# A change to a kernel

A Trainium2 kernel in raw Bass. Each change is traced through the code before it is run; then its result is given, and at the end why.

## The inputs

From the reference program:

~~~python
kernel_name = 'mk_cond_seq_d1_seqx_r4_0da689'
~~~

The reference program's inputs, by name, type and shape:

~~~text
x: float32 [16, 256, 256]
condB_t: float32 [16]
L0_cond_W1: float32 [128, 512]
L0_cond_b1: float32 [512]
L0_cond_W2: float32 [512, 512]
L0_cond_b2: float32 [512]
L0_cond_Wsc: float32 [512, 256]
L0_cond_bsc: float32 [256]
L0_cond_Wsh: float32 [512, 256]
L0_cond_bsh: float32 [256]
L0_cond_gamma: float32 [256, 256]
L0_cond_beta: float32 [256, 256]
L0_cond_W_in: float32 [256, 256]
L0_cond_b_in: float32 [256]
L0_cond_W_out: float32 [256, 256]
L0_cond_b_out: float32 [256]
~~~

## The kernel

This version passes the check below.

~~~python
from contextlib import ExitStack
import math
import numpy as np
import concourse.bass as bass
from concourse import mybir
F32 = mybir.dt.float32
BF16 = mybir.dt.bfloat16
ALU = mybir.AluOpType
ACT = mybir.ActivationFunctionType
AX = mybir.AxisListType
P = 128
B, S, D = 16, 256, 256
E = 128
H = 4 * E
C = D // P
KH = H // P
BP = 2
NP = B // BP
EPS = 1e-5
assert C == 2
GROUPS = ((0, 1), (1, 2), (2, 3), (3, 5), (5, NP))
CHAIN_OF_STEP = {0: 2, 1: 3, 3: 4}
N_WARM = 26
WARM_BETWEEN = 2
TURN_1 = 6.25
TURN_2 = 17.0 / 512.0
TURN_3 = 2.0 * math.pi - TURN_1 - TURN_2
ROUND = 1.5 * 2.0 ** 23
PI_BELOW = 3.1415925
COL_B1, COL_B2, COL_BSC, COL_BSH, COL_BIN, COL_BOUT = 0, KH, 2 * KH, 2 * KH + C, 2 * KH + 2 * C, 2 * KH + 3 * C
N_BIAS = 2 * KH + 4 * C
COL_FREQ, COL_TURNS, COL_PHASE = 0, 1, 2
def build(nc, x, t, w1, w2, wsc, wsh, biases, gamma, beta, w_in, w_out, enc, out):
    with ExitStack() as ctx:
        def sb(name, shape, dt=F32):
            return ctx.enter_context(nc.sbuf_tensor(name, shape, dt))
        def sem(name):
            return ctx.enter_context(nc.semaphore(name))
        x_sb = sb("x_sb", [P, NP, C, BP, S])
        act1 = sb("act1", [P, NP, C, BP, S])
        act2 = sb("act2", [P, 2, C, BP, S])
        o_sb = sb("o_sb", [P, 2, C, BP, S])
        squares = sb("squares", [P, S], BF16)
        w1_sb = sb("w1_sb", [P, H])
        w2_sb = sb("w2_sb", [P, KH, H])
        wss_sb = sb("wss_sb", [P, KH, 2, D])
        win_sb = sb("win_sb", [P, C, D])
        wout_sb = sb("wout_sb", [P, C, D])
        gamma_sb = sb("gamma_sb", [P, C, S])
        beta_sb = sb("beta_sb", [P, C, S])
        bias_sb = sb("bias_sb", [P, N_BIAS])
        enc_sb = sb("enc_sb", [P, 3])
        t_sb = sb("t_sb", [P, B])
        mean_w = sb("mean_w", [P, P])
        wsum = sb("wsum", [P, C])
        wmean = sb("wmean", [P, C])
        minus_half = sb("minus_half", [P, B])
        zeros = sb("zeros", [P, 512], BF16)
        angle = sb("angle", [P, B])
        turns = sb("turns", [P, B])
        h0 = sb("h0", [P, B])
        h1 = sb("h1", [P, KH, B])
        h2 = sb("h2", [P, KH, B])
        cond = sb("cond", [P, 2, C, B])
        mean_b = sb("mean_b", [P, 1])
        b_in_c = sb("b_in_c", [P, C])
        bn = sb("bn", [P, B, 6])
        part = sb("part", [P, B, 2])
        dev = sb("dev", [P, B])
        dev2 = sb("dev2", [P, B])
        neg_m1 = sb("neg_m1", [P, B])
        var1 = sb("var1", [P, B])
        rstd1 = sb("rstd1", [P, B])
        rowsum = sb("rowsum", [P, NP, C, BP])
        shift2 = sb("shift2", [P, NP, C, BP])
        wrow = sb("wrow", [P, NP, C, BP])
        wrow_sum = sb("wrow_sum", [P, NP, BP])
        sumsq = sb("sumsq", [P, NP, C, BP])
        sumsq_sum = sb("sumsq_sum", [P, NP, BP])
        var2 = sb("var2", [P, NP, BP])
        rstd2 = sb("rstd2", [P, NP, BP])
        big = [ctx.enter_context(nc.psum_tensor(f"big{i}", [P, C, BP * S], F32)) for i in range(3)]
        stat1 = ctx.enter_context(nc.psum_tensor("stat1", [P, 512], F32))
        stat2 = ctx.enter_context(nc.psum_tensor("stat2", [P, 512], F32))
        t_in, enc_in, w1_in, bias_in, w2_in = sem("t_in"), sem("enc_in"), sem("w1_in"), sem("bias_in"), sem("w2_in")
        wsc_in, wsh_in, win_in, wout_in = sem("wsc_in"), sem("wsh_in"), sem("win_in"), sem("wout_in")
        gamma_in, beta_in = sem("gamma_in"), sem("beta_in")
        x_in = [sem(f"x_in{p}") for p in range(NP)]
        out_done = [[sem(f"out_done{i}_{c}") for c in range(C)] for i in range(2)]
        enc_step = sem("enc_step")
        zeros_set, consts_set = sem("zeros_set"), sem("consts_set")
        h0_ready, h1_mm, h1_ready = sem("h0_ready"), sem("h1_mm"), sem("h1_ready")
        h2_mm, h2_ready, cond_mm, cond_ready = sem("h2_mm"), sem("h2_ready"), sem("cond_mm"), sem("cond_ready")
        wsum_ready, wmean_ready = sem("wsum_ready"), sem("wmean_ready")
        mean_b_mm, mean_b_ready, b_in_c_ready = sem("mean_b_mm"), sem("mean_b_ready"), sem("b_in_c_ready")
        bn_done, part_ready = sem("bn_done"), sem("part_ready")
        mean1_mm, dev_ready, dev2_ready = sem("mean1_mm"), sem("dev_ready"), sem("dev2_ready")
        negm1_ready, var1_mm, var1_ready = sem("negm1_ready"), sem("var1_mm"), sem("var1_ready")
        rstd1_ready, centred, scaled, z1_ready = sem("rstd1_ready"), sem("centred"), sem("scaled"), sem("z1_ready")
        scaled_first, z1_first_ready = sem("scaled_first"), sem("z1_first_ready")
        act1_ready, mean2_mm, y_mm = sem("act1_ready"), sem("mean2_mm"), sem("y_mm")
        wrow_ready, wrow_sum_ready, sumsq_sum_ready = sem("wrow_ready"), sem("wrow_sum_ready"), sem("sumsq_sum_ready")
        shift2_ready, squared, var2_mm, var2_ready = sem("shift2_ready"), sem("squared"), sem("var2_mm"), sem("var2_ready")
        rstd2_ready, weighted, z2_ready, act2_ready = sem("rstd2_ready"), sem("weighted"), sem("z2_ready"), sem("act2_ready")
        o_mm, o_ready = sem("o_mm"), sem("o_ready")
        def bias_col(col, k=0):
            return bias_sb[:, col + k:col + k + 1]
        def pool_batches(p):
            return p if p < 2 else BP * p - 2
        def y_slot(p):
            return big[(0 if p == 0 else 2 * p - 1) % 3]
        def o_slot(p):
            return big[(2 * p + 2 if p < NP - 1 else 2 * p + 1) % 3]
        def y_wait_free(pe, p):
            if p == 2:
                pe.wait_ge(weighted, C * BP)
            elif p > 2:
                pe.wait_ge(o_ready, C * (p - 2))
        def o_wait_free(pe, p):
            if p < NP - 1:
                if p > 0:
                    pe.wait_ge(weighted, C * BP * (p + 1))
            else:
                pe.wait_ge(o_ready, C * (NP - 2))
        block = ctx.enter_context(nc.Block())
        @block.sync
        def _(sp):
            def load_x(p):
                sp.dma_start(x_sb[:, p], x[p]).then_inc(x_in[p], 16)
            sp.dma_start(t_sb[:], t.rearrange("(a b) -> a b", a=1).to_broadcast([P, B])).then_inc(t_in, 16)
            sp.dma_start(enc_sb[:], enc).then_inc(enc_in, 16)
            sp.dma_start(bias_sb[:], biases).then_inc(bias_in, 16)
            sp.dma_start(w1_sb[:], w1).then_inc(w1_in, 16)
            sp.dma_start(w2_sb[:], w2.rearrange("(k p) n -> p k n", p=P)).then_inc(w2_in, 16)
            load_x(0)
            sp.dma_start(wss_sb[:, :, 0, :], wsc.rearrange("(k p) n -> p k n", p=P)).then_inc(wsc_in, 16)
            sp.dma_start(wss_sb[:, :, 1, :], wsh.rearrange("(k p) n -> p k n", p=P)).then_inc(wsh_in, 16)
            sp.dma_start(gamma_sb[:], gamma).then_inc(gamma_in, 16)
            sp.dma_start(beta_sb[:], beta).then_inc(beta_in, 16)
            load_x(1)
            sp.dma_start(win_sb[:], w_in.rearrange("(k p) n -> p k n", p=P)).then_inc(win_in, 16)
            load_x(2)
            load_x(3)
            sp.dma_start(wout_sb[:], w_out.rearrange("(k p) n -> p k n", p=P)).then_inc(wout_in, 16)
            for p in range(4, NP):
                load_x(p)
            for p in range(NP):
                for c in range(C):
                    sp.wait_ge(o_ready, C * p + c + 1)
                    sp.dma_start(out[p, :, c], o_sb[:, p % 2, c]).then_inc(out_done[p % 2][c], 16)
            for slot in out_done:
                for done in slot:
                    sp.wait_ge(done, 16 * (NP // 2))
        @block.gpsimd
        def _(pool):
            nc.gpsimd.memset(minus_half[:], -0.5)
            nc.gpsimd.memset(mean_w[:], 1.0 / P).then_inc(consts_set, 1)
            pool.wait_ge(consts_set, 1)
            def layer1_rstd(g):
                lo, hi = BP * GROUPS[g][0], BP * GROUPS[g][1]
                pool.wait_ge(var1_ready, g + 1)
                nc.gpsimd.tensor_tensor(rstd1[:, lo:hi], var1[:, lo:hi], minus_half[:, lo:hi], ALU.pow).then_inc(rstd1_ready, 1)
            def layer1_input(p, batches=range(BP)):
                if p == 0:
                    pool.wait_ge(gamma_in, 16)
                    pool.wait_ge(beta_in, 16)
                for b in batches:
                    pool.wait_ge(centred, BP * p + b + 1)
                    nc.gpsimd.tensor_tensor(act1[:, p, :, b], act1[:, p, :, b], gamma_sb[:], ALU.mult).then_inc(scaled, 1)
                for b in batches:
                    pool.wait_ge(scaled, pool_batches(p) + batches.index(b) + 1)
                    nc.gpsimd.tensor_tensor(act1[:, p, :, b], act1[:, p, :, b], beta_sb[:], ALU.add).then_inc(z1_ready, 1)
            def layer2_rstd(p):
                pool.wait_ge(var2_ready, p + 1)
                nc.gpsimd.tensor_tensor(rstd2[:, p], var2[:, p], minus_half[:, 0:BP], ALU.pow).then_inc(rstd2_ready, 1)
            layer1_rstd(0)
            layer1_input(0, range(1, BP))
            layer1_rstd(1)
            layer1_input(1, range(1, BP))
            for p in range(NP):
                if CHAIN_OF_STEP.get(p):
                    layer1_rstd(CHAIN_OF_STEP[p])
                layer2_rstd(p)
                if p + 2 < NP:
                    layer1_input(p + 2)
        @block.scalar
        def _(act):
            nc.scalar.preload_act_table_set("silu_and_others")
            act.wait_ge(enc_step, 8)
            nc.scalar.activation(h0[:], angle[:], ACT.Sin).then_inc(h0_ready, 1)
            act.wait_ge(h1_mm, 1)
            act.wait_ge(bias_in, 16)
            for k in range(KH):
                nc.scalar.activation(h1[:, k], big[0][:, 0, k * B:(k + 1) * B], ACT.Silu,
                                     bias=bias_col(COL_B1, k)).then_inc(h1_ready, 1)
            def modulated_silu(buf, p, b, c, **kw):
                i = BP * p + b
                return nc.scalar.activation(buf[:, c, b], buf[:, c, b], ACT.Silu, bias=cond[:, 1, c, i:i + 1],
                                            scale=cond[:, 0, c, i:i + 1], **kw)
            def activate1(p):
                act.wait_ge(z1_ready, pool_batches(p + 1))
                if p < 2:
                    act.wait_ge(z1_first_ready, p + 1)
                for c in range(C):
                    for b in range(BP):
                        modulated_silu(act1[:, p], p, b, c,
                                       accum_out=rowsum[:, p, c, b:b + 1]).then_inc(act1_ready, 1)
            def square2(p):
                act.wait_ge(shift2_ready, p + 1)
                for c in range(C):
                    act.wait_ge(y_mm, C * p + c + 1)
                    for b in range(BP):
                        if C * BP * p + BP * c + b:
                            act.wait_ge(squared, C * BP * p + BP * c + b)
                        nc.scalar.activation(squares[:], y_slot(p)[:, c, b * S:(b + 1) * S], ACT.Square,
                                             bias=shift2[:, p, c, b:b + 1],
                                             accum_out=sumsq[:, p, c, b:b + 1]).then_inc(squared, 1)
            def activate2(p):
                for b in range(BP):
                    act.wait_ge(z2_ready, BP * p + b + 1)
                    for c in range(C):
                        modulated_silu(act2[:, p % 2], p, b, c).then_inc(act2_ready, 1)
            act.wait_ge(cond_ready, 1)
            activate1(0)
            for p in range(NP):
                if p > 0:
                    activate2(p - 1)
                square2(p)
                if p + 1 < NP:
                    activate1(p + 1)
            activate2(NP - 1)
        @block.vector
        def _(dve):
            nc.vector.memset(zeros[:], 0.0).then_inc(zeros_set, 1)
            dve.wait_ge(t_in, 16)
            dve.wait_ge(enc_in, 16)
            nc.vector.tensor_scalar(angle[:], t_sb[:], 5000.0, enc_sb[:, COL_FREQ:COL_FREQ + 1],
                                    ALU.mult, ALU.mult).then_inc(enc_step, 1)
            dve.wait_ge(enc_step, 1)
            nc.vector.tensor_scalar(turns[:], angle[:], 1.0 / (2.0 * math.pi), enc_sb[:, COL_TURNS:COL_TURNS + 1],
                                    ALU.mult, ALU.add).then_inc(enc_step, 1)
            dve.wait_ge(enc_step, 2)
            nc.vector.tensor_scalar(turns[:], turns[:], ROUND, -ROUND, ALU.add, ALU.add).then_inc(enc_step, 1)
            for n, part_of_turn in enumerate((TURN_1, TURN_2, TURN_3)):
                dve.wait_ge(enc_step, 3 + n)
                nc.vector.scalar_tensor_tensor(angle[:], turns[:], -part_of_turn, angle[:],
                                               ALU.mult, ALU.add).then_inc(enc_step, 1)
            dve.wait_ge(enc_step, 6)
            nc.vector.tensor_scalar(angle[:], angle[:], enc_sb[:, COL_PHASE:COL_PHASE + 1], PI_BELOW,
                                    ALU.add, ALU.min).then_inc(enc_step, 1)
            dve.wait_ge(enc_step, 7)
            nc.vector.tensor_scalar(angle[:], angle[:], -PI_BELOW, None, ALU.max).then_inc(enc_step, 1)
            def stats1(p):
                dve.wait_ge(x_in[p], 16)
                for b in range(BP * p, BP * (p + 1)):
                    nc.vector.bn_stats(bn[:, b], x_sb[:, p, :, b % BP]).then_inc(bn_done, 1)
                for b in range(BP * p, BP * (p + 1)):
                    dve.wait_ge(bn_done, b + 1)
                    nc.vector.bn_aggr(part[:, b], bn[:, b]).then_inc(part_ready, 1)
            def stats1_deviation(g):
                lo, hi = BP * GROUPS[g][0], BP * GROUPS[g][1]
                dve.wait_ge(mean1_mm, g + 1)
                nc.vector.tensor_tensor(dev[:, lo:hi], part[:, lo:hi, 0], stat1[:, lo:hi], ALU.subtract).then_inc(dev_ready, 1)
                nc.vector.tensor_scalar(neg_m1[:, lo:hi], stat1[:, lo:hi], -1.0, None, ALU.mult).then_inc(negm1_ready, 1)
                dve.wait_ge(dev_ready, g + 1)
                nc.vector.tensor_tensor(dev2[:, lo:hi], dev[:, lo:hi], dev[:, lo:hi], ALU.mult).then_inc(dev2_ready, 1)
            def stats1_variance(g):
                lo, hi = BP * GROUPS[g][0], BP * GROUPS[g][1]
                dve.wait_ge(var1_mm, g + 1)
                nc.vector.tensor_scalar(var1[:, lo:hi], stat1[:, lo:hi], EPS, None, ALU.add).then_inc(var1_ready, 1)
            def centre1(p):
                g = next(n for n, (lo, hi) in enumerate(GROUPS) if lo <= p < hi)
                dve.wait_ge(rstd1_ready, g + 1)
                dve.wait_ge(negm1_ready, g + 1)
                for b in range(BP):
                    i = BP * p + b
                    nc.vector.tensor_scalar(act1[:, p, :, b], x_sb[:, p, :, b], neg_m1[:, i:i + 1], rstd1[:, i:i + 1],
                                            ALU.add, ALU.mult).then_inc(centred, 1)
            def first_input(p):
                if p == 0:
                    dve.wait_ge(gamma_in, 16)
                    dve.wait_ge(beta_in, 16)
                dve.wait_ge(centred, BP * p + 1)
                nc.vector.tensor_tensor(act1[:, p, :, 0], act1[:, p, :, 0], gamma_sb[:], ALU.mult).then_inc(scaled_first, 1)
                dve.wait_ge(scaled_first, p + 1)
                nc.vector.tensor_tensor(act1[:, p, :, 0], act1[:, p, :, 0], beta_sb[:], ALU.add).then_inc(z1_first_ready, 1)
            def mean2_partial(p):
                dve.wait_ge(act1_ready, C * BP * (p + 1))
                nc.vector.tensor_tensor(wrow[:, p], rowsum[:, p], wmean[:].unsqueeze(2).to_broadcast([P, C, BP]),
                                        ALU.mult).then_inc(wrow_ready, 1)
                dve.wait_ge(wrow_ready, p + 1)
                nc.vector.tensor_tensor(wrow_sum[:, p], wrow[:, p, 0], wrow[:, p, 1], ALU.add).then_inc(wrow_sum_ready, 1)
            def mean_shift2(p):
                dve.wait_ge(mean2_mm, p + 1)
                nc.vector.tensor_tensor(shift2[:, p], b_in_c[:].unsqueeze(2).to_broadcast([P, C, BP]),
                                        stat2[:, 0:BP].unsqueeze(1).to_broadcast([P, C, BP]),
                                        ALU.subtract).then_inc(shift2_ready, 1)
            def variance2(p):
                dve.wait_ge(var2_mm, p + 1)
                nc.vector.tensor_scalar(var2[:, p], stat2[:, 0:BP], float(P) / (S * D), EPS,
                                        ALU.mult, ALU.add).then_inc(var2_ready, 1)
            def weight2(p):
                dve.wait_ge(squared, C * BP * (p + 1))
                nc.vector.tensor_tensor(sumsq_sum[:, p], sumsq[:, p, 0], sumsq[:, p, 1], ALU.add).then_inc(sumsq_sum_ready, 1)
                if p >= 2:
                    dve.wait_ge(o_mm, C * (p - 1))
                for c in range(C):
                    for b in range(BP):
                        nc.vector.scalar_tensor_tensor(act2[:, p % 2, c, b], y_slot(p)[:, c, b * S:(b + 1) * S],
                                                       shift2[:, p, c, b:b + 1], gamma_sb[:, c],
                                                       ALU.add, ALU.mult).then_inc(weighted, 1)
            def normalise2(p):
                dve.wait_ge(rstd2_ready, p + 1)
                dve.wait_ge(weighted, C * BP * (p + 1))
                for b in range(BP):
                    nc.vector.scalar_tensor_tensor(act2[:, p % 2, :, b], act2[:, p % 2, :, b], rstd2[:, p, b:b + 1],
                                                   beta_sb[:], ALU.mult, ALU.add).then_inc(z2_ready, 1)
            def finish(p):
                for c in range(C):
                    if p >= 2:
                        dve.wait_ge(out_done[p % 2][c], 16 * (p // 2))
                    dve.wait_ge(o_mm, C * p + c + 1)
                    nc.vector.scalar_tensor_tensor(o_sb[:, p % 2, c].rearrange("q b s -> q (b s)"), o_slot(p)[:, c],
                                                   bias_col(COL_BOUT, c),
                                                   x_sb[:, p, c].rearrange("q b s -> q (b s)"),
                                                   ALU.add, ALU.add).then_inc(o_ready, 1)
            stats1(0)
            stats1_deviation(0)
            stats1_variance(0)
            dve.wait_ge(bias_in, 16)
            dve.wait_ge(h2_mm, 1)
            nc.vector.tensor_tensor(h2[:], big[1][:, 0, 0:KH * B].rearrange("p (k b) -> p k b", k=KH),
                                    bias_sb[:, COL_B2:COL_B2 + KH].unsqueeze(2).to_broadcast([P, KH, B]),
                                    ALU.add).then_inc(h2_ready, 1)
            centre1(0)
            first_input(0)
            dve.wait_ge(cond_mm, 1)
            nc.vector.tensor_tensor(cond[:].rearrange("p a c b -> p (a c) b"),
                                    big[2][:, 0, 0:2 * C * B].rearrange("p (k b) -> p k b", k=2 * C),
                                    bias_sb[:, COL_BSC:COL_BSC + 2 * C].unsqueeze(2).to_broadcast([P, 2 * C, B]),
                                    ALU.add).then_inc(cond_ready, 1)
            stats1(1)
            stats1_deviation(1)
            dve.wait_ge(win_in, 16)
            nc.vector.tensor_reduce(wsum[:], win_sb[:], AX.X, ALU.add).then_inc(wsum_ready, 1)
            stats1_variance(1)
            dve.wait_ge(mean_b_mm, 1)
            nc.vector.tensor_scalar(mean_b[:], stat2[:, 0:1], 1.0 / C, None, ALU.mult).then_inc(mean_b_ready, 1)
            dve.wait_ge(wsum_ready, 1)
            nc.vector.tensor_scalar(wmean[:], wsum[:], float(P) / (S * D), None, ALU.mult).then_inc(wmean_ready, 1)
            dve.wait_ge(mean_b_ready, 1)
            nc.vector.tensor_scalar(b_in_c[:], bias_sb[:, COL_BIN:COL_BIN + C], mean_b[:, 0:1], None,
                                    ALU.subtract).then_inc(b_in_c_ready, 1)
            dve.wait_ge(wmean_ready, 1)
            dve.wait_ge(b_in_c_ready, 1)
            mean2_partial(0)
            mean_shift2(0)
            centre1(1)
            first_input(1)
            stats1(2)
            for p in range(NP):
                if p > 0:
                    mean2_partial(p)
                    mean_shift2(p)
                if CHAIN_OF_STEP.get(p):
                    stats1_deviation(CHAIN_OF_STEP[p])
                if p < 3:
                    stats1(2 * p + 3)
                if CHAIN_OF_STEP.get(p):
                    stats1_variance(CHAIN_OF_STEP[p])
                weight2(p)
                variance2(p)
                if p + 2 < NP:
                    centre1(p + 2)
                normalise2(p)
                if p < 2:
                    stats1(2 * p + 4)
                if p > 0:
                    finish(p - 1)
            finish(NP - 1)
        @block.tensor
        def _(pe):
            def warm(n):
                for _ in range(n):
                    nc.tensor.matmul(big[2][:, 1], zeros[:, 0:P], zeros[:], start=True, stop=True)
            def mean1(g):
                lo, hi = BP * GROUPS[g][0], BP * GROUPS[g][1]
                if g > 0:
                    pe.wait_ge(var1_ready, g)
                pe.wait_ge(part_ready, hi)
                nc.tensor.matmul(stat1[:, lo:hi], mean_w[:], part[:, lo:hi, 0], start=True, stop=True).then_inc(mean1_mm, 1)
            def variance1(g):
                lo, hi = BP * GROUPS[g][0], BP * GROUPS[g][1]
                pe.wait_ge(negm1_ready, g + 1)
                pe.wait_ge(dev2_ready, g + 1)
                nc.tensor.matmul(stat1[:, lo:hi], mean_w[:], part[:, lo:hi, 1], start=True, stop=False)
                nc.tensor.matmul(stat1[:, lo:hi], mean_w[:], dev2[:, lo:hi], start=False, stop=True).then_inc(var1_mm, 1)
            def product(acc, w, act_in, c, chunk_wait=None):
                for k in range(C):
                    if chunk_wait is not None:
                        chunk_wait(k)
                    mm = nc.tensor.matmul(acc[:, c], w[:, k, c * P:(c + 1) * P],
                                          act_in[:, k].rearrange("p b s -> p (b s)"),
                                          start=(k == 0), stop=(k == C - 1))
                return mm
            def layer1(p):
                y_wait_free(pe, p)
                if p == 0:
                    pe.wait_ge(win_in, 16)
                    pe.wait_ge(cond_ready, 1)
                if p == 0:
                    mean1(1)
                product(y_slot(p), win_sb, act1[:, p], 0,
                        lambda k: pe.wait_ge(act1_ready, C * BP * p + BP * (k + 1))).then_inc(y_mm, 1)
                if p == 0:
                    variance1(1)
                pe.wait_ge(wrow_sum_ready, p + 1)
                if p == 0:
                    pe.wait_ge(mean_b_ready, 1)
                else:
                    pe.wait_ge(var2_ready, p)
                nc.tensor.matmul(stat2[:, 0:BP], mean_w[:], wrow_sum[:, p], start=True, stop=True).then_inc(mean2_mm, 1)
                if CHAIN_OF_STEP.get(p):
                    mean1(CHAIN_OF_STEP[p])
                product(y_slot(p), win_sb, act1[:, p], 1).then_inc(y_mm, 1)
                if CHAIN_OF_STEP.get(p):
                    variance1(CHAIN_OF_STEP[p])
            def variance2(p):
                pe.wait_ge(shift2_ready, p + 1)
                pe.wait_ge(sumsq_sum_ready, p + 1)
                nc.tensor.matmul(stat2[:, 0:BP], mean_w[:], sumsq_sum[:, p], start=True, stop=True).then_inc(var2_mm, 1)
            def layer2(p, c):
                if c == 0:
                    o_wait_free(pe, p)
                    pe.wait_ge(act2_ready, C * BP * (p + 1))
                    if p == 0:
                        pe.wait_ge(wout_in, 16)
                product(o_slot(p), wout_sb, act2[:, p % 2], c).then_inc(o_mm, 1)
            pe.wait_ge(zeros_set, 1)
            warm(N_WARM)
            pe.wait_ge(h0_ready, 1)
            pe.wait_ge(w1_in, 16)
            for n in range(KH):
                mm = nc.tensor.matmul(big[0][:, 0, n * B:(n + 1) * B], w1_sb[:, n * P:(n + 1) * P], h0[:], start=True, stop=True)
            mm.then_inc(h1_mm, 1)
            warm(4)
            pe.wait_ge(h1_ready, KH)
            pe.wait_ge(w2_in, 16)
            pe.wait_ge(consts_set, 1)
            for n in range(KH):
                for k in range(KH):
                    mm = nc.tensor.matmul(big[1][:, 0, n * B:(n + 1) * B], w2_sb[:, k, n * P:(n + 1) * P], h1[:, k],
                                          start=(k == 0), stop=(k == KH - 1))
                warm(WARM_BETWEEN)
                if n == KH // 2:
                    mean1(0)
            mm.then_inc(h2_mm, 1)
            variance1(0)
            pe.wait_ge(bias_in, 16)
            for c in range(C):
                mm = nc.tensor.matmul(stat2[:, 0:1], mean_w[:], bias_col(COL_BIN, c), start=(c == 0), stop=(c == C - 1))
            mm.then_inc(mean_b_mm, 1)
            warm(2)
            pe.wait_ge(h2_ready, 1)
            pe.wait_ge(wsc_in, 16)
            pe.wait_ge(wsh_in, 16)
            for n in range(2 * C):
                for k in range(KH):
                    mm = nc.tensor.matmul(big[2][:, 0, n * B:(n + 1) * B], wss_sb[:, k, n // C, (n % C) * P:(n % C + 1) * P],
                                          h2[:, k], start=(k == 0), stop=(k == KH - 1))
                if n < 2 * C - 1:
                    warm(WARM_BETWEEN)
            mm.then_inc(cond_mm, 1)
            warm(8)
            for p in range(NP):
                layer1(p)
                if p > 0:
                    layer2(p - 1, 0)
                variance2(p)
                if p > 0:
                    layer2(p - 1, 1)
            layer2(NP - 1, 0)
            layer2(NP - 1, 1)
def kernel(x, condB_t, L0_cond_W1, L0_cond_b1, L0_cond_W2, L0_cond_b2, L0_cond_Wsc, L0_cond_bsc, L0_cond_Wsh,
           L0_cond_bsh, L0_cond_gamma, L0_cond_beta, L0_cond_W_in, L0_cond_b_in, L0_cond_W_out, L0_cond_b_out):
    import concourse.bacc as bacc
    from concourse.bass_utils import run_bass_kernel_spmd
    def cols(a):
        return np.asarray(a).reshape(-1, P).T
    def features_first(a):
        return np.ascontiguousarray(np.asarray(a).T.reshape(C, P, S).transpose(1, 0, 2))
    half = E // 2
    freqs = np.exp(np.arange(half, dtype=np.float32) * np.float32(-math.log(10000.0) / (half - 1)))
    enc = np.zeros((P, 3), np.float32)
    enc[:, COL_FREQ] = np.tile(freqs, 2)
    enc[half:, COL_TURNS] = 0.25
    enc[half:, COL_PHASE] = math.pi / 2
    arrays = {
        "x": np.ascontiguousarray(np.asarray(x).reshape(NP, BP, S, C, P).transpose(0, 4, 3, 1, 2)),
        "t": np.ascontiguousarray(condB_t),
        "w1": np.ascontiguousarray(L0_cond_W1),
        "w2": np.ascontiguousarray(L0_cond_W2),
        "wsc": np.ascontiguousarray(L0_cond_Wsc),
        "wsh": np.ascontiguousarray(L0_cond_Wsh),
        "biases": np.ascontiguousarray(np.concatenate(
            [cols(a) for a in (L0_cond_b1, L0_cond_b2, L0_cond_bsc, L0_cond_bsh, L0_cond_b_in, L0_cond_b_out)], axis=1)),
        "gamma": features_first(L0_cond_gamma),
        "beta": features_first(L0_cond_beta),
        "w_in": np.ascontiguousarray(L0_cond_W_in),
        "w_out": np.ascontiguousarray(L0_cond_W_out),
        "enc": enc,
    }
    nc = bacc.Bacc("TRN2", target_bir_lowering=False, num_devices=1)
    args = {n: nc.dram_tensor(f"{n}_dram", a.shape, mybir.dt.from_np(a.dtype), kind="ExternalInput").ap()
            for n, a in arrays.items()}
    out = nc.dram_tensor("out_dram", (NP, P, C, BP, S), F32, kind="ExternalOutput").ap()
    build(nc, out=out, **args)
    r = run_bass_kernel_spmd(nc, [{f"{n}_dram": a for n, a in arrays.items()}], core_ids=[0])
    got = r.results[0]["out_dram"]
    return np.ascontiguousarray(got.transpose(0, 3, 4, 2, 1)).reshape(B, S, D)
~~~

## The check

Each version is built for the chip and then run in the instruction-level simulator with its race detector on. The run must end, and the outputs must be finite and agree with the reference within bounds. A version can fail by a data race, a semaphore race, a deadlock, NaN or inf, wrong values, a read of memory that it has not written, or a refusal by the build. The simulator fills memory that was never written with NaN and refuses most reads of bytes that still belong to an earlier tile. The race detector takes semaphore waits and drains, with what follows from them, as order. Queue order serves between TensorE's matmuls and transposes, except in the row-tile case below; on another engine it does not order a compute instruction's write after an earlier compute instruction's read, whatever the distance. It also counts as data races, when nothing orders them, two engines on one PSUM bank and 32-partition quadrant, reads included; two matmuls from different row tiles of one tiling mode into one bank and quadrant; and two Pool instructions in which different Q7 cores both read or both write the same 16 partitions, the cores being counted from each operand's start partition. A wait on an engine's compute instruction covers its earlier compute instructions. Most reads of SBUF or PSUM bytes last written under another tensor's name are refused, padding included.

## Change 1, to the kernel above

~~~diff
--- before.py
+++ after.py
@@ -18,9 +18,15 @@
 NP = B // BP
 EPS = 1e-5
 assert C == 2
-GROUPS = ((0, 1), (1, 2), (2, 3), (3, 5), (5, NP))
-CHAIN_OF_STEP = {0: 2, 1: 3, 3: 4}
-N_WARM = 26
+GROUPS = ((0, 1), (1, 2), (2, 3), (3, 4), (4, 6), (6, NP))
+CHAIN_OF_STEP = {0: 2, 1: 3, 2: 4, 3: 5}
+N_WARM = 12
+STATS_OF_STEP = {0: (3,), 1: (4, 5), 2: (6, 7)}
+CENTRE_OF_STEP = {0: (2,), 1: (3,), 2: (4, 5), 3: (6,), 4: (7,)}
+SHARED = 3
+PRODUCTS = ["Y0", "Y1"] + [f"{layer}{p + 2 if layer == 'Y' else p}" for p in range(NP - 2) for layer in "YO"] + [f"O{NP - 2}", f"O{NP - 1}"]
+ACCUMULATORS = 3
+WARM_AFTER = 4
 WARM_BETWEEN = 2
 TURN_1 = 6.25
 TURN_2 = 17.0 / 512.0
@@ -38,8 +44,8 @@
             return ctx.enter_context(nc.semaphore(name))
         x_sb = sb("x_sb", [P, NP, C, BP, S])
         act1 = sb("act1", [P, NP, C, BP, S])
-        act2 = sb("act2", [P, 2, C, BP, S])
-        o_sb = sb("o_sb", [P, 2, C, BP, S])
+        act2 = sb("act2", [P, NP, C, BP, S])
+        o_sb = sb("o_sb", [P, NP, C, BP, S])
         squares = sb("squares", [P, S], BF16)
         w1_sb = sb("w1_sb", [P, H])
         w2_sb = sb("w2_sb", [P, KH, H])
@@ -79,14 +85,14 @@
         sumsq_sum = sb("sumsq_sum", [P, NP, BP])
         var2 = sb("var2", [P, NP, BP])
         rstd2 = sb("rstd2", [P, NP, BP])
-        big = [ctx.enter_context(nc.psum_tensor(f"big{i}", [P, C, BP * S], F32)) for i in range(3)]
+        big = [ctx.enter_context(nc.psum_tensor(f"big{i}", [P, C, BP * S], F32)) for i in range(ACCUMULATORS)]
         stat1 = ctx.enter_context(nc.psum_tensor("stat1", [P, 512], F32))
         stat2 = ctx.enter_context(nc.psum_tensor("stat2", [P, 512], F32))
         t_in, enc_in, w1_in, bias_in, w2_in = sem("t_in"), sem("enc_in"), sem("w1_in"), sem("bias_in"), sem("w2_in")
         wsc_in, wsh_in, win_in, wout_in = sem("wsc_in"), sem("wsh_in"), sem("win_in"), sem("wout_in")
         gamma_in, beta_in = sem("gamma_in"), sem("beta_in")
         x_in = [sem(f"x_in{p}") for p in range(NP)]
-        out_done = [[sem(f"out_done{i}_{c}") for c in range(C)] for i in range(2)]
+        out_done = sem("out_done")
         enc_step = sem("enc_step")
         zeros_set, consts_set = sem("zeros_set"), sem("consts_set")
         h0_ready, h1_mm, h1_ready = sem("h0_ready"), sem("h1_mm"), sem("h1_ready")
@@ -106,22 +112,20 @@
         def bias_col(col, k=0):
             return bias_sb[:, col + k:col + k + 1]
         def pool_batches(p):
-            return p if p < 2 else BP * p - 2
+            return BP * p - min(p, SHARED)
         def y_slot(p):
-            return big[(0 if p == 0 else 2 * p - 1) % 3]
+            return big[PRODUCTS.index(f"Y{p}") % ACCUMULATORS]
         def o_slot(p):
-            return big[(2 * p + 2 if p < NP - 1 else 2 * p + 1) % 3]
-        def y_wait_free(pe, p):
-            if p == 2:
-                pe.wait_ge(weighted, C * BP)
-            elif p > 2:
-                pe.wait_ge(o_ready, C * (p - 2))
-        def o_wait_free(pe, p):
-            if p < NP - 1:
-                if p > 0:
-                    pe.wait_ge(weighted, C * BP * (p + 1))
-            else:
-                pe.wait_ge(o_ready, C * (NP - 2))
+            return big[PRODUCTS.index(f"O{p}") % ACCUMULATORS]
+        def wait_accumulator(pe, name):
+            n = PRODUCTS.index(name)
+            if n >= ACCUMULATORS:
+                last = PRODUCTS[n - ACCUMULATORS]
+                q = int(last[1:])
+                if last[0] == "Y":
+                    pe.wait_ge(weighted, C * BP * (q + 1))
+                else:
+                    pe.wait_ge(o_ready, C * (q + 1))
         block = ctx.enter_context(nc.Block())
         @block.sync
         def _(sp):
@@ -135,9 +139,9 @@
             load_x(0)
             sp.dma_start(wss_sb[:, :, 0, :], wsc.rearrange("(k p) n -> p k n", p=P)).then_inc(wsc_in, 16)
             sp.dma_start(wss_sb[:, :, 1, :], wsh.rearrange("(k p) n -> p k n", p=P)).then_inc(wsh_in, 16)
+            load_x(1)
             sp.dma_start(gamma_sb[:], gamma).then_inc(gamma_in, 16)
             sp.dma_start(beta_sb[:], beta).then_inc(beta_in, 16)
-            load_x(1)
             sp.dma_start(win_sb[:], w_in.rearrange("(k p) n -> p k n", p=P)).then_inc(win_in, 16)
             load_x(2)
             load_x(3)
@@ -147,10 +151,8 @@
             for p in range(NP):
                 for c in range(C):
                     sp.wait_ge(o_ready, C * p + c + 1)
-                    sp.dma_start(out[p, :, c], o_sb[:, p % 2, c]).then_inc(out_done[p % 2][c], 16)
-            for slot in out_done:
-                for done in slot:
-                    sp.wait_ge(done, 16 * (NP // 2))
+                    sp.dma_start(out[p, :, c], o_sb[:, p, c]).then_inc(out_done, 16)
+            sp.wait_ge(out_done, 16 * C * NP)
         @block.gpsimd
         def _(pool):
             nc.gpsimd.memset(minus_half[:], -0.5)
@@ -178,11 +180,13 @@
             layer1_rstd(1)
             layer1_input(1, range(1, BP))
             for p in range(NP):
+                if p > 0:
+                    layer2_rstd(p - 1)
                 if CHAIN_OF_STEP.get(p):
                     layer1_rstd(CHAIN_OF_STEP[p])
-                layer2_rstd(p)
                 if p + 2 < NP:
-                    layer1_input(p + 2)
+                    layer1_input(p + 2, range(1 if p + 2 < SHARED else 0, BP))
+            layer2_rstd(NP - 1)
         @block.scalar
         def _(act):
             nc.scalar.preload_act_table_set("silu_and_others")
@@ -199,7 +203,7 @@
                                             scale=cond[:, 0, c, i:i + 1], **kw)
             def activate1(p):
                 act.wait_ge(z1_ready, pool_batches(p + 1))
-                if p < 2:
+                if p < SHARED:
                     act.wait_ge(z1_first_ready, p + 1)
                 for c in range(C):
                     for b in range(BP):
@@ -219,15 +223,18 @@
                 for b in range(BP):
                     act.wait_ge(z2_ready, BP * p + b + 1)
                     for c in range(C):
-                        modulated_silu(act2[:, p % 2], p, b, c).then_inc(act2_ready, 1)
+                        modulated_silu(act2[:, p], p, b, c).then_inc(act2_ready, 1)
             act.wait_ge(cond_ready, 1)
             activate1(0)
+            activate1(1)
             for p in range(NP):
-                if p > 0:
+                if p >= SHARED:
                     activate2(p - 1)
                 square2(p)
-                if p + 1 < NP:
-                    activate1(p + 1)
+                if 0 < p < SHARED:
+                    activate2(p - 1)
+                if p + 2 < NP:
+                    activate1(p + 2)
             activate2(NP - 1)
         @block.vector
         def _(dve):
@@ -302,81 +309,82 @@
             def weight2(p):
                 dve.wait_ge(squared, C * BP * (p + 1))
                 nc.vector.tensor_tensor(sumsq_sum[:, p], sumsq[:, p, 0], sumsq[:, p, 1], ALU.add).then_inc(sumsq_sum_ready, 1)
-                if p >= 2:
-                    dve.wait_ge(o_mm, C * (p - 1))
                 for c in range(C):
                     for b in range(BP):
-                        nc.vector.scalar_tensor_tensor(act2[:, p % 2, c, b], y_slot(p)[:, c, b * S:(b + 1) * S],
+                        nc.vector.scalar_tensor_tensor(act2[:, p, c, b], y_slot(p)[:, c, b * S:(b + 1) * S],
                                                        shift2[:, p, c, b:b + 1], gamma_sb[:, c],
                                                        ALU.add, ALU.mult).then_inc(weighted, 1)
             def normalise2(p):
                 dve.wait_ge(rstd2_ready, p + 1)
                 dve.wait_ge(weighted, C * BP * (p + 1))
                 for b in range(BP):
-                    nc.vector.scalar_tensor_tensor(act2[:, p % 2, :, b], act2[:, p % 2, :, b], rstd2[:, p, b:b + 1],
+                    nc.vector.scalar_tensor_tensor(act2[:, p, :, b], act2[:, p, :, b], rstd2[:, p, b:b + 1],
                                                    beta_sb[:], ALU.mult, ALU.add).then_inc(z2_ready, 1)
             def finish(p):
                 for c in range(C):
-                    if p >= 2:
-                        dve.wait_ge(out_done[p % 2][c], 16 * (p // 2))
                     dve.wait_ge(o_mm, C * p + c + 1)
-                    nc.vector.scalar_tensor_tensor(o_sb[:, p % 2, c].rearrange("q b s -> q (b s)"), o_slot(p)[:, c],
+                    nc.vector.scalar_tensor_tensor(o_sb[:, p, c].rearrange("q b s -> q (b s)"), o_slot(p)[:, c],
                                                    bias_col(COL_BOUT, c),
                                                    x_sb[:, p, c].rearrange("q b s -> q (b s)"),
                                                    ALU.add, ALU.add).then_inc(o_ready, 1)
             stats1(0)
             stats1_deviation(0)
-            stats1_variance(0)
             dve.wait_ge(bias_in, 16)
             dve.wait_ge(h2_mm, 1)
             nc.vector.tensor_tensor(h2[:], big[1][:, 0, 0:KH * B].rearrange("p (k b) -> p k b", k=KH),
                                     bias_sb[:, COL_B2:COL_B2 + KH].unsqueeze(2).to_broadcast([P, KH, B]),
                                     ALU.add).then_inc(h2_ready, 1)
+            stats1_variance(0)
             centre1(0)
+            stats1(1)
             first_input(0)
+            stats1_deviation(1)
+            dve.wait_ge(mean_b_mm, 1)
+            nc.vector.tensor_scalar(mean_b[:], stat2[:, 0:1], 1.0 / C, None, ALU.mult).then_inc(mean_b_ready, 1)
+            dve.wait_ge(win_in, 16)
+            nc.vector.tensor_reduce(wsum[:], win_sb[:], AX.X, ALU.add).then_inc(wsum_ready, 1)
+            dve.wait_ge(mean_b_ready, 1)
+            nc.vector.tensor_scalar(b_in_c[:], bias_sb[:, COL_BIN:COL_BIN + C], mean_b[:, 0:1], None,
+                                    ALU.subtract).then_inc(b_in_c_ready, 1)
+            dve.wait_ge(wsum_ready, 1)
+            nc.vector.tensor_scalar(wmean[:], wsum[:], float(P) / (S * D), None, ALU.mult).then_inc(wmean_ready, 1)
             dve.wait_ge(cond_mm, 1)
             nc.vector.tensor_tensor(cond[:].rearrange("p a c b -> p (a c) b"),
                                     big[2][:, 0, 0:2 * C * B].rearrange("p (k b) -> p k b", k=2 * C),
                                     bias_sb[:, COL_BSC:COL_BSC + 2 * C].unsqueeze(2).to_broadcast([P, 2 * C, B]),
                                     ALU.add).then_inc(cond_ready, 1)
-            stats1(1)
-            stats1_deviation(1)
-            dve.wait_ge(win_in, 16)
-            nc.vector.tensor_reduce(wsum[:], win_sb[:], AX.X, ALU.add).then_inc(wsum_ready, 1)
             stats1_variance(1)
-            dve.wait_ge(mean_b_mm, 1)
-            nc.vector.tensor_scalar(mean_b[:], stat2[:, 0:1], 1.0 / C, None, ALU.mult).then_inc(mean_b_ready, 1)
-            dve.wait_ge(wsum_ready, 1)
-            nc.vector.tensor_scalar(wmean[:], wsum[:], float(P) / (S * D), None, ALU.mult).then_inc(wmean_ready, 1)
-            dve.wait_ge(mean_b_ready, 1)
-            nc.vector.tensor_scalar(b_in_c[:], bias_sb[:, COL_BIN:COL_BIN + C], mean_b[:, 0:1], None,
-                                    ALU.subtract).then_inc(b_in_c_ready, 1)
+            stats1(2)
+            centre1(1)
             dve.wait_ge(wmean_ready, 1)
             dve.wait_ge(b_in_c_ready, 1)
             mean2_partial(0)
-            mean_shift2(0)
-            centre1(1)
             first_input(1)
-            stats1(2)
             for p in range(NP):
                 if p > 0:
-                    mean2_partial(p)
-                    mean_shift2(p)
+                    variance2(p - 1)
+                mean_shift2(p)
                 if CHAIN_OF_STEP.get(p):
                     stats1_deviation(CHAIN_OF_STEP[p])
-                if p < 3:
-                    stats1(2 * p + 3)
+                for q in STATS_OF_STEP.get(p, ()):
+                    stats1(q)
+                if p >= 3:
+                    finish(p - 3)
+                if p > 0:
+                    normalise2(p - 1)
                 if CHAIN_OF_STEP.get(p):
                     stats1_variance(CHAIN_OF_STEP[p])
+                for q in CENTRE_OF_STEP.get(p, ()):
+                    centre1(q)
+                    if q < SHARED:
+                        first_input(q)
                 weight2(p)
-                variance2(p)
-                if p + 2 < NP:
-                    centre1(p + 2)
-                normalise2(p)
-                if p < 2:
-                    stats1(2 * p + 4)
-                if p > 0:
-                    finish(p - 1)
+                if p + 1 < NP:
+                    mean2_partial(p + 1)
+            variance2(NP - 1)
+            finish(NP - 3)
+            normalise2(NP - 1)
+            finish(NP - 2)
             finish(NP - 1)
         @block.tensor
         def _(pe):
@@ -403,39 +411,24 @@
                                           act_in[:, k].rearrange("p b s -> p (b s)"),
                                           start=(k == 0), stop=(k == C - 1))
                 return mm
-            def layer1(p):
-                y_wait_free(pe, p)
-                if p == 0:
-                    pe.wait_ge(win_in, 16)
-                    pe.wait_ge(cond_ready, 1)
-                if p == 0:
-                    mean1(1)
-                product(y_slot(p), win_sb, act1[:, p], 0,
-                        lambda k: pe.wait_ge(act1_ready, C * BP * p + BP * (k + 1))).then_inc(y_mm, 1)
-                if p == 0:
-                    variance1(1)
+            def mean2(p):
                 pe.wait_ge(wrow_sum_ready, p + 1)
                 if p == 0:
                     pe.wait_ge(mean_b_ready, 1)
                 else:
                     pe.wait_ge(var2_ready, p)
                 nc.tensor.matmul(stat2[:, 0:BP], mean_w[:], wrow_sum[:, p], start=True, stop=True).then_inc(mean2_mm, 1)
-                if CHAIN_OF_STEP.get(p):
-                    mean1(CHAIN_OF_STEP[p])
-                product(y_slot(p), win_sb, act1[:, p], 1).then_inc(y_mm, 1)
-                if CHAIN_OF_STEP.get(p):
-                    variance1(CHAIN_OF_STEP[p])
             def variance2(p):
                 pe.wait_ge(shift2_ready, p + 1)
                 pe.wait_ge(sumsq_sum_ready, p + 1)
                 nc.tensor.matmul(stat2[:, 0:BP], mean_w[:], sumsq_sum[:, p], start=True, stop=True).then_inc(var2_mm, 1)
             def layer2(p, c):
                 if c == 0:
-                    o_wait_free(pe, p)
+                    wait_accumulator(pe, f"O{p}")
                     pe.wait_ge(act2_ready, C * BP * (p + 1))
                     if p == 0:
                         pe.wait_ge(wout_in, 16)
-                product(o_slot(p), wout_sb, act2[:, p % 2], c).then_inc(o_mm, 1)
+                product(o_slot(p), wout_sb, act2[:, p], c).then_inc(o_mm, 1)
             pe.wait_ge(zeros_set, 1)
             warm(N_WARM)
             pe.wait_ge(h0_ready, 1)
@@ -452,7 +445,7 @@
                     mm = nc.tensor.matmul(big[1][:, 0, n * B:(n + 1) * B], w2_sb[:, k, n * P:(n + 1) * P], h1[:, k],
                                           start=(k == 0), stop=(k == KH - 1))
                 warm(WARM_BETWEEN)
-                if n == KH // 2:
+                if n == 1:
                     mean1(0)
             mm.then_inc(h2_mm, 1)
             variance1(0)
@@ -470,17 +463,39 @@
                                           h2[:, k], start=(k == 0), stop=(k == KH - 1))
                 if n < 2 * C - 1:
                     warm(WARM_BETWEEN)
+                if n == 2:
+                    mean1(1)
             mm.then_inc(cond_mm, 1)
-            warm(8)
+            variance1(1)
+            warm(WARM_AFTER)
+            pe.wait_ge(win_in, 16)
+            pe.wait_ge(cond_ready, 1)
             for p in range(NP):
-                layer1(p)
-                if p > 0:
-                    layer2(p - 1, 0)
-                variance2(p)
-                if p > 0:
-                    layer2(p - 1, 1)
-            layer2(NP - 1, 0)
-            layer2(NP - 1, 1)
+                squares_late = 0 < p < SHARED
+                if p > 0 and not squares_late:
+                    variance2(p - 1)
+                wait_accumulator(pe, f"Y{p}")
+                product(y_slot(p), win_sb, act1[:, p], 0,
+                        lambda k: pe.wait_ge(act1_ready, C * BP * p + BP * (k + 1))).then_inc(y_mm, 1)
+                if CHAIN_OF_STEP.get(p):
+                    mean1(CHAIN_OF_STEP[p])
+                if squares_late:
+                    variance2(p - 1)
+                else:
+                    mean2(p)
+                product(y_slot(p), win_sb, act1[:, p], 1).then_inc(y_mm, 1)
+                if CHAIN_OF_STEP.get(p):
+                    variance1(CHAIN_OF_STEP[p])
+                if squares_late:
+                    mean2(p)
+                if p >= 2:
+                    layer2(p - 2, 0)
+                    if p == NP - 1:
+                        variance2(p)
+                    layer2(p - 2, 1)
+            for p in range(NP - 2, NP):
+                layer2(p, 0)
+                layer2(p, 1)
 def kernel(x, condB_t, L0_cond_W1, L0_cond_b1, L0_cond_W2, L0_cond_b2, L0_cond_Wsc, L0_cond_bsc, L0_cond_Wsh,
            L0_cond_bsh, L0_cond_gamma, L0_cond_beta, L0_cond_W_in, L0_cond_b_in, L0_cond_W_out, L0_cond_b_out):
     import concourse.bacc as bacc
~~~

### Trace

1. Diff inventory, in order.
- Constants: GROUPS becomes six groups; CHAIN_OF_STEP = {0:2, 1:3, 2:4, 3:5}; new schedule tables, SHARED, PRODUCTS.
- `act2` and `o_sb` grow from 2 to NP slots.
- `out_done` becomes one semaphore.
- `y_slot`/`o_slot` index PRODUCTS; `wait_accumulator` replaces the two free-waits.
- SP: x[1] is loaded earlier; out DMAs all count on `out_done`.
- Pool: `layer2_rstd` lags one step; batch 0 of p=2 goes to the Vector engine.
- ACT: `activate1` runs two ahead; `activate2` moves around `square2`.
- Vector: prologue reordered; loop rewritten; waits on `o_mm` and `out_done` removed.
- PE: `mean2` split out, mean1(0)/mean1(1) moved, main loop rewritten with `squares_late`.

2. Space. x_sb, act1, act2 and o_sb are each 8·2·2·256·4 = 32 KiB, 128 KiB in all. The weights (w1 2, w2 8, wss 8, win 2, wout 2), gamma and beta (4) and the small tensors add about 32 KiB. About 160 KiB is well below the roughly 208 KiB usable. PSUM stays at 3·2+2 = 8 banks.

3. Removed waits. `dve.wait_ge(o_mm, C * (p - 1))` protected reuse of an act2 slot, and the `out_done` wait protected reuse of an o_sb slot. With `act2[:, p]` and `o_sb[:, p]` no slot is reused. The final `sp.wait_ge(out_done, 16 * C * NP)` = 256 equals 16 DMAs × 16, the full total, so DMAs sharing the semaphore cannot satisfy it early.

4. Accumulators. PRODUCTS is Y0 Y1 Y2 O0 Y3 O1 Y4 O2 Y5 O3 Y6 O4 Y7 O5 O6 O7, with slots 0 1 2 0 1 2 and so on. The PE loop issues Y(p), then O(p-2) from p=2, then O6 and O7: the same order. O0 waits `weighted` 4 (Y0 read); Y3 waits 8 (Y1); Y4 waits `o_ready` 2 (O0); O5 waits `weighted` 28 (Y6); O6 waits `o_ready` 10 (O4); O7 waits `weighted` 32 (Y7). `weight2` itself waits `squared`, so the ACT reads are covered too. Slots 0, 1 and 2 held h1, h2 and cond earlier; PE waits h1_ready, h2_ready and cond_ready before Y0.

5. Prologue, Vector against PE. Vector: stats1(0), deviation(0) needs mean1_mm 1; PE issues mean1(0) at n==1, needing part_ready 2. Vector then waits h2_mm, which PE raises before variance1(0). variance(0) needs var1_mm 1, and PE gives it after deviation(0) has raised negm1_ready and dev2_ready. deviation(1) needs mean1_mm 2; PE's mean1(1) at n==2 needs var1_ready 1, part_ready 4 and h2_ready, all earlier on the Vector queue. cond_mm then follows, and PE's variance1(1) needs negm1_ready 2, raised before Vector waits cond_mm. No cycle here.

6. stat1 and stat2 bank sharing in the prologue. mean1(1) waits var1_ready 1, after the last Vector read of stat1. mean2(0) waits mean_b_ready, after Vector's read of stat2. Both banks are ordered.

7. Step p=0. PE: Y0 chunk 0 needs act1_ready 4; ACT's activate1(0) needs z1_ready pool_batches(1) = 1 and z1_first_ready 1. mean1(2) needs part_ready 6, and stats1(2) is in the prologue. mean2(0) needs wrow_sum_ready 1, given by mean2_partial(0). Then Y0 chunk 1, then variance1(2) waiting negm1_ready 3. Vector: mean_shift2(0) needs mean2_mm 1, already issued by PE ahead of variance1(2); deviation(2) raises negm1_ready to 3. stats1(3) follows, var1_mm 3 arrives, then centre1(2) after Pool's rstd(2). weight2(0) needs squared 4 from ACT, which has shift2_ready 1 and y_mm 2. mean2_partial(1) needs act1_ready 8: activate1(1) needs z1_ready 2 and z1_first_ready 2, both supplied. Step 0 completes.

8. Step p=1 on PE: `squares_late = 0 < p < SHARED` is true. Y1 chunk 0 (act1_ready 6, 8), mean1(3) (var1_ready 3, part_ready 8 from stats1(3)), variance2(0) (shift2_ready 1, sumsq_sum_ready 1) giving var2_mm 1, Y1 chunk 1 giving y_mm 4. Next comes `if CHAIN_OF_STEP.get(p): variance1(CHAIN_OF_STEP[p])`, i.e. variance1(3), which opens with `pe.wait_ge(negm1_ready, g + 1)` = 4. Only after it does `if squares_late: mean2(p)` issue mean2(1), the second increment of mean2_mm.

9. Who raises negm1_ready to 4? Only stats1_deviation increments it, once per group: groups 0 and 1 in the prologue, group 2 at step 0, so it stands at 3. Group 3 is at Vector step 1, whose order is `variance2(p - 1)`, `mean_shift2(p)`, then `stats1_deviation(CHAIN_OF_STEP[p])`. mean_shift2(1) opens with `dve.wait_ge(mean2_mm, p + 1)` = 2, and mean2_mm is 1.

10. Could anything else free either side? mean2_mm is incremented only in PE's `mean2`, whose calls are mean2(0) in the non-late branch and mean2(1) behind the blocked wait. PE waits for negm1_ready 4 and Vector for mean2_mm 2, each behind the other in one in-order stream. The first step differs because mean2(0) precedes variance1(2). The cycle holds on every schedule; p=2 would repeat it with group 4.

11. Remaining places. Pool's counts: pool_batches(3) = 6-3 = 3, matching one batch each for p = 0, 1, 2; pool_batches(4) = 5. First-batch counts reach 3 with first_input(2), as activate1(2) asks. ACT at p=1 waits shift2_ready 2 in square2(1), so it too stops behind mean_shift2(1). Pool supplies neither missing semaphore. Before the stop, stat1 rewrites wait var1_ready in mean1 and negm1_ready and dev2_ready in variance1, and stat2's variance2(0) waits shift2_ready 1, while Vector's next read waits var2_mm 1, so no unordered pair appears.

12. Weighing. The accumulator rotation, the removed waits and the stat banks up to step 1 are covered by their waits. The cycle PE variance1(3) → negm1_ready 4 → Vector mean_shift2(1) → mean2_mm 2 → PE mean2(1) is certain. The forecast is a deadlock at step 1.

Verdict before the run: it deadlocks (chance of passing: 2 in 100).

### Result

The version deadlocked.

~~~text
DeadlockException: Deadlock detected!
simulate(): machine quiescent with 29 timeline(s) still parked — deadlock:
  core 0 I-132: parked on SemWait { wait: SyncWait { sync_type: semaphore, id: 142, ant_name: Some("var1_ready"), wait_mode: sem_ge_imm, wait_value: Some(4), wait_reg: None }, receive_overhead_ns: 35 }
  core 0 I-233: parked on SemWait { wait: SyncWait { sync_type: semaphore, id: 155, ant_name: Some("shift2_ready"), wait_mode: sem_ge_imm, wait_value: Some(2), wait_reg: None }, receive_overhead_ns: 4 }
  core 0 I-510: parked on SemWait { wait: SyncWait { sync_type: semaphore, id: 150, ant_name: Some("mean2_mm"), wait_mode: sem_ge_imm, wait_value: Some(2), wait_reg: None }, receive_overhead_ns: 7 }
[cut]
~~~

## Trying a fix

Steps 8 to 10 found this. Timeline I-510, `mean2_mm` 2, is the Vector engine in `mean_shift2(1)`; I-233, `shift2_ready` 2, and I-132, `var1_ready` 4, are ACT and Pool behind it. The late branch must issue `mean2(p)` before `variance1`, for groups 3 and 4 alike.

~~~diff
--- before.py
+++ after.py
@@ -485,8 +485,8 @@
                     mean2(p)
                 product(y_slot(p), win_sb, act1[:, p], 1).then_inc(y_mm, 1)
+                if squares_late:
+                    mean2(p)
                 if CHAIN_OF_STEP.get(p):
                     variance1(CHAIN_OF_STEP[p])
-                if squares_late:
-                    mean2(p)
                 if p >= 2:
                     layer2(p - 2, 0)
~~~

`mean2(1)` needs `wrow_sum_ready` 2 and `var2_ready` 1, neither behind `mean_shift2(1)`. Its result frees the Vector engine to raise `negm1_ready` to 4; step 2 repeats this with counts 3, 2 and 5. `stat1` and `stat2` are separate banks and every rewrite keeps its wait. No count or size changes. Followed through the last product, the later steps show no cycle; a race hidden behind the stop is the remaining risk. Chance of passing: 90 in 100.

The patched version passed the check.

The pass confirms that moving `mean2(p)` ahead of `variance1` opens the cycle at steps 1 and 2 and that no fault behind it remained for the check to find (not run on a chip). It cures the fault: no wait is added, and `variance1` now queues behind `mean2`'s two waits. "The late branch must issue `mean2(p)` before `variance1`" is too strong: by the code, `stats1_deviation` ahead of `mean_shift2(p)` on Vector would also do, unrun.

## Why change 1 failed

An engine's stream is in order, so an increment must not stand behind a wait that can be met only by an instruction which, on the other engine, stands behind the wait for that increment. This comes from the two instruction orders in the code. Before the change, `layer1` kept the matmul into `mean2_mm` ahead of `variance1(CHAIN_OF_STEP[p])`, so `mean_shift2` before `stats1_deviation` was safe in the loop. The Trainium skill's "Debugging Trainium Hangs" names unsatisfiable semaphore waits as a cause of hangs, so a chip would hang too.

The trace in hindsight. The forecast before the first run was right, and by the real cause; steps 8 to 10 decided it. Step 11's claim that ACT stops behind `mean_shift2(1)` matches the message. Recounted and holding: `negm1_ready` 3 after step 0, `y_mm` 4, `part_ready` 8, the accumulator waits 4, 8, 2, 28, 10 and 32, and the final `out_done` of 256. The deadlocked run did not reach the later accumulator waits; the patched version keeps those lines unchanged, runs through them and passes. No step rested on omitted lines or a guess.

To carry over. When a software-pipelined loop gets a separate order for some steps on one engine, write out both engines' wait and increment order for each distinct form of such a step and check that no increment sits behind a wait that can be met only from behind the other engine's wait for that same increment.
